# A change to a kernel

A Trainium2 kernel in raw Bass. Each change is traced through the code before it is run; then its result is given, and at the end why.

## The inputs

From the reference program:

~~~python
kernel_name = 'mk_gnn_preln_d4_gnn_r32_3932f2'
~~~

The reference program's inputs, by name, type and shape:

~~~text
x: float32 [50000, 128]
src: int32 [50000]
dst: int32 [50000]
edge_type_8: int32 [50000]
edge_weight: float32 [50000]
L0_gnn_W1: float32 [128, 128]
L0_gnn_b1: float32 [128]
L0_gnn_g1: float32 [128]
L0_gnn_bt1: float32 [128]
L0_gnn_We1: float32 [256, 128]
L0_gnn_be1: float32 [128]
L0_gnn_We2: float32 [128, 1]
L0_gnn_be2: float32 [1]
L0_gnn_Wn1: float32 [128, 128]
L0_gnn_bn1: float32 [128]
L0_gnn_Wn2: float32 [128, 1]
L0_gnn_bn2: float32 [1]
L0_gnn_Wg: float32 [256, 128]
L0_gnn_bg: float32 [128]
L0_gnn_g2: float32 [128]
L0_gnn_bt2: float32 [128]
L1_gnn_W: float32 [128, 128]
L1_gnn_b: float32 [128]
L1_gnn_alpha: float32 []
L2_gnn_W1l: float32 [128, 256]
L2_gnn_W1r: float32 [128, 256]
L2_gnn_b1: float32 [256]
L2_gnn_bn_gamma: float32 [256]
L2_gnn_bn_beta: float32 [256]
L2_gnn_bn_mean: float32 [256]
L2_gnn_bn_var: float32 [256]
L2_gnn_W2l: float32 [256, 128]
L2_gnn_W2r: float32 [256, 128]
L2_gnn_b2: float32 [128]
L3_gnn_weight: float32 [8, 128, 128]
L3_gnn_self_loop_weight: float32 [128, 128]
L3_gnn_bias: float32 [128]
~~~

## The kernel

This version passes the check below. Parts that the changes do not touch are left out, as marked.

~~~python
from contextlib import ExitStack
import concourse.bass as bass
from concourse import mybir
F32 = mybir.dt.float32
I32 = mybir.dt.int32
U8 = mybir.dt.uint8
ALU = mybir.AluOpType
ACT = mybir.ActivationFunctionType
AX_X = mybir.AxisListType.X
P = 128
D = 128
Q = 4
GROUP = P * Q
N = 50000
E = 50000
NG = -(-N // GROUP)
LAST_P = (N - (NG - 1) * GROUP) // Q
EG = -(-E // GROUP)
U4 = 4
SCATTER_LAG = 6
LIST_LEAD = 3
STEPS = -(-(EG + SCATTER_LAG) // U4)
FIRST = 3
HEAD = 3
EMORE = STEPS * U4 + LIST_LEAD
NB = -(-NG // U4)
AW = D + 1
XW = D + 2
NOWHERE = 1 << 20
EPS = 1e-5
ROOT_START = 0x5F3759DF
class Group:
    def __init__(self, number, slot, turn, parts, reverse=False):
        self.n, self.slot, self.turn, self.parts = number, slot, turn, parts
        self.half = slot % 2
        self.row = ((NG - 1) * GROUP + number * -GROUP) if reverse else number * GROUP
class Step:
    def __init__(self, i, h, unroll, groups, nodes=True, reverse=False):
        self.i, self.h, self.unroll, self.groups = i, h, unroll, groups
        self.nodes, self.reverse = nodes, reverse
    def at(self, lag):
        k = self.h - lag
        n = self.i * self.unroll + k
        if isinstance(n, int) and not 0 <= n < self.groups:
            return None
        short = self.nodes and isinstance(n, int) and n == (0 if self.reverse else NG - 1)
        return Group(n, k % self.unroll, self.i + k // self.unroll, LAST_P if short else P, self.reverse)
def pipeline(eng, body, depth, unroll, groups):
    first = -(-(depth + unroll) // unroll)
    last = (groups - 1) // unroll
    for t in range(first * unroll):
        body(Step(t // unroll, t % unroll, unroll, groups))
    with eng.Fori(first, last) as i:
        for h in range(unroll):
            body(Step(i, h, unroll, groups))
    for t in range(last * unroll, groups + depth):
        body(Step(t // unroll, t % unroll, unroll, groups))
def done(eng, sem, g):
    eng.wait_ge(sem, g.n + 1)
def free(eng, sem, g, slots):
    if isinstance(g.n, int) and g.n < slots:
        return
    eng.wait_ge(sem, g.n + (1 - slots))
def landed(eng, sems, g, dmas=1):
    eng.wait_ge(sems[g.slot], g.turn * (16 * dmas) + 16 * dmas)
def drained(eng, sems, g, dmas=1):
    if isinstance(g.turn, int) and g.turn == 0:
        return
    eng.wait_ge(sems[g.slot], g.turn * (16 * dmas))
class Phase:
    def __init__(self, nc, name):
        self.nc, self.name, self.stack, self.held = nc, name, ExitStack(), []
    def __enter__(self):
        self.stack.__enter__()
        return self
    def __exit__(self, *a):
        self.stack.__exit__(*a)
        if a[0] is None and self.held:
            self.nc.clear_and_free_semaphores(self.held)
            self.nc.all_engine_barrier()
    def sb(self, name, shape, dt=F32):
        return self.stack.enter_context(self.nc.sbuf_tensor(f"{self.name}_{name}", shape, dt))
    def ps(self, name, shape=(P, Q * P)):
        return self.stack.enter_context(self.nc.psum_tensor(f"{self.name}_{name}", list(shape), F32))
    def sem(self, name):
        self.held.append(self.nc.alloc_semaphore(f"{self.name}_{name}"))
        return self.held[-1]
    def sems(self, name, n):
        return [self.sem(f"{name}{k}") for k in range(n)]
    def block(self):
        return self.stack.enter_context(self.nc.Block())
def q4(ap, w=P):
    return ap.rearrange("p (q w) -> p q w", w=w)
def nodes(table, g, lo=0, hi=None):
    w = table.shape[1]
    hi = w if hi is None else hi
    rows = table[bass.ds(g.row, g.parts * Q), lo:hi]
    return rows.rearrange("(p q) w -> p q w", q=Q)
def at_list(g):
    return g.n * -1 + (EMORE - 1)
def over_q(ap, parts):
    return ap[0:parts, :].unsqueeze(1).to_broadcast([parts, Q, ap.shape[1]])
def over_w(ap, parts, w=D):
    return ap[0:parts].unsqueeze(2).to_broadcast([parts, Q, w])
def hold(eng, passed):
    eng.sem_inc(passed, 1)
def statistics(dve, tile, sums, mv, parts, inc, g, passed):
    for q in range(Q):
        last = dve.bn_stats(sums[0:parts, q, :], tile[0:parts, q, 0:D])
    last.then_inc(inc, 1)
    done(dve, inc, g)
    hold(dve, passed)
    for q in range(Q):
        last = dve.bn_aggr(mv[0:parts, q, :], sums[0:parts, q, :])
    return last
def setup_phase(nc, a, c, s):
    with Phase(nc, "setup") as ph:
        ones = EG
        tail = E - (EG - 1) * GROUP
        dst = ph.sb("dst", [ones, GROUP], I32)
        prev = ph.sb("prev", [ones, GROUP], I32)
        nxt = ph.sb("nxt", [ones, GROUP], I32)
        srci = ph.sb("srci", [ones, GROUP], I32)
        typi = ph.sb("typi", [ones, GROUP], I32)
        same = ph.sb("same", [ones, GROUP])
        same8 = ph.sb("same8", [ones, GROUP], U8)
        typ8 = ph.sb("typ8", [ones, GROUP], U8)
        ends = ph.sb("ends", [ones, GROUP])
        no_marks = ph.sb("no_marks", [EMORE - EG, 2 * GROUP], U8)
        borders = ph.sb("borders", [ones, NB])
        bordi = ph.sb("bordi", [ones, NB], I32)
        group_in = ph.sb("group_in", [ones, NB])
        needi = ph.sb("needi", [1, NB], I32)
        lists = [ph.sb(n, [ones, GROUP]) for n in ("src", "dstf", "scat", "ew", "count")]
        src, dstf, scat, ew, count = lists
        whole = ph.sb("whole", [ones, GROUP])
        zero = ph.sb("zero", [ones, GROUP])
        onef = ph.sb("onef", [ones, GROUP])
        carry = ph.sb("carry", [1, 3, P])
        carryc = ph.sb("carryc", [ones, 1])
        w1t = ph.sb("w1t", [P, D])
        bn = ph.sb("bn", [P, 4, 2])
        pT = ph.ps("pT", (P, 512))
        pR = ph.ps("pR", (P, 512))
        pW = ph.ps("pW", (P, 512))
        fill = ph.sem("fill")
# ... lines 147 to 184 left out
        for half in range(2):
            loads.append((c["bns"][:, 2 + half:3 + half],
                          a["L2_gnn_b1"][half * P:(half + 1) * P].rearrange("(n a) -> n a", a=1)))
        def edge_list(eng, tile, v, shift=0):
            n = 0
            lo = 1 if shift < 0 else 0
            if lo:
                eng.dma_start(tile[0:1, 1:GROUP], row(v[0:GROUP - 1])).then_inc(edges, 16)
                n += 1
            full = v[lo * GROUP + shift:(EG - 1) * GROUP + shift].rearrange("(p j) -> p j", j=GROUP)
            eng.dma_start(tile[lo:EG - 1, :], full).then_inc(edges, 16)
            cut = max(shift, 0)
            eng.dma_start(tile[EG - 1:EG, 0:tail - cut],
                          row(v[(EG - 1) * GROUP + shift:E + shift - cut])).then_inc(edges, 16)
            return n + 2
        n_edge_dmas = 2 * 5 + 3
        @block.sync
        def _(sp):
            sp.wait_ge(fill, 6)
            n = edge_list(sp, dst, a["dst"]) + edge_list(sp, prev, a["dst"], -1)
            n += edge_list(sp, nxt, a["dst"], 1) + edge_list(sp, srci, a["src"])
            n += edge_list(sp, typi, a["edge_type_8"]) + edge_list(sp, ew, a["edge_weight"])
            assert n == n_edge_dmas
            for out, in_ in loads:
                sp.dma_start(out, in_, allow_slow_non_contiguous=True).then_inc(weights, 16)
            sp.wait_ge(conv, 2)
            sp.dma_start(s["marks"][EMORE - EG:EMORE, 0:GROUP], same8[:, :]).then_inc(tables, 16)
            sp.dma_start(s["marks"][EMORE - EG:EMORE, GROUP:2 * GROUP], typ8[:, :]).then_inc(tables, 16)
            sp.dma_start(s["marks"][0:EMORE - EG, :], no_marks[:, :]).then_inc(tables, 16)
            sp.wait_ge(tables, 48)
            sp.wait_ge(weights, 16 * len(loads))
        @block.gpsimd
        def _(pl):
            pl.memset(c["ident"][:, :], 0.0).then_inc(pool, 1)
            pl.memset(c["power"][:, :], -0.5)
            pl.memset(c["eps"][:, :], EPS)
            pl.memset(c["zeros"][:, :, :], 0.0)
            pl.memset(onef[:, :], 1.0)
            pl.iota(bordi[:, :], [[-U4 * GROUP, NB]], base=(NG - U4) * GROUP, channel_multiplier=0)
            pl.memset(zero[:, :], 0.0).then_inc(pool, 1)
            pl.wait_ge(pool, 2)
            pl.affine_select(out=c["ident"][:, :], in_=c["ident"][:, :], compare_op=ALU.not_equal, fill=1.0,
                             base=0, pattern=[[-1, P]], channel_multiplier=1).then_inc(pool, 1)
            pl.wait_ge(weights, 16 * len(loads))
            pl.tensor_scalar(bn[:, 3, :], bn[:, 3, :], EPS, None, ALU.add).then_inc(pool, 1)
            pl.wait_ge(pool, 4)
            pl.tensor_tensor(bn[:, 3, :], bn[:, 3, :], c["power"][:, 0:2], ALU.pow).then_inc(pool, 1)
            pl.wait_ge(pool, 5)
            pl.tensor_tensor(c["bns"][:, 0:2], bn[:, 0, :], bn[:, 3, :], ALU.mult).then_inc(pool, 1)
            pl.tensor_tensor(bn[:, 2, :], c["bns"][:, 2:4], bn[:, 2, :], ALU.subtract).then_inc(pool, 1)
            pl.wait_ge(pool, 7)
            pl.tensor_tensor(bn[:, 2, :], bn[:, 2, :], c["bns"][:, 0:2], ALU.mult).then_inc(pool, 1)
            pl.wait_ge(pool, 8)
            pl.tensor_tensor(c["bns"][:, 2:4], bn[:, 2, :], bn[:, 1, :], ALU.add).then_inc(pool, 1)
        @block.vector
        def _(dve):
            steps = [0]
            def step(ins):
                steps[0] += 1
                ins.then_inc(chain, 1)
                dve.wait_ge(chain, steps[0])
            dve.memset(dst[:, :], NOWHERE).then_inc(fill, 1)
            dve.memset(prev[:, :], -1).then_inc(fill, 1)
            dve.memset(nxt[:, :], NOWHERE).then_inc(fill, 1)
            dve.memset(srci[:, :], 0).then_inc(fill, 1)
            dve.memset(typi[:, :], 0).then_inc(fill, 1)
            dve.memset(ew[:, :], 0.0).then_inc(fill, 1)
            dve.memset(no_marks[:, :], 0)
            for k, v in enumerate((0.0, 0.0, float(NOWHERE), 0.0, 0.0)):
                dve.memset(c["lists"][:, k, 0:EMORE - EG, :], v)
            dve.wait_ge(edges, 16 * n_edge_dmas)
            step(dve.tensor_tensor(same[:, :], dst[:, :], nxt[:, :], ALU.is_equal))
            dve.tensor_copy(same8[:, :], same[:, :]).then_inc(conv, 1)
            dve.tensor_copy(typ8[:, :], typi[:, :]).then_inc(conv, 1)
            step(dve.tensor_tensor(ends[:, :], dst[:, :], prev[:, :], ALU.is_equal))
            step(dve.tensor_scalar(ends[:, :], ends[:, :], float(NOWHERE), None, ALU.mult))
            step(dve.tensor_tensor(scat[:, :], ends[:, :], dst[:, :], ALU.add))
            step(dve.tensor_copy(src[:, :], srci[:, :]))
            step(dve.tensor_scalar(dstf[:, :], dst[:, :], float(N - 1), None, ALU.min))
            dve.wait_ge(pool, 2)
            step(dve.tensor_tensor_scan(count[:, ::-1], same[:, ::-1], onef[:, :], 0.0, ALU.mult, ALU.add))
            step(dve.tensor_tensor_scan(whole[:, ::-1], same[:, ::-1], zero[:, :], 1.0, ALU.mult, ALU.add))
            dve.wait_ge(pe, 1)
            step(dve.tensor_copy(carry[0:1, 0, 0:EG], pR[0:1, 0:EG]))
            step(dve.tensor_copy(carry[0:1, 1, 0:EG], pR[0:1, P:P + EG]))
            step(dve.memset(carry[0:1, 2, EG - 1:EG], 0.0))
            step(dve.tensor_tensor_scan(carry[0:1, 2, EG - 2::-1], carry[0:1, 1, EG - 1:0:-1], carry[0:1, 0, EG - 1:0:-1],
                                        0.0, ALU.mult, ALU.add))
            dve.wait_ge(pe, 2)
            step(dve.tensor_copy(carryc[:, :], pR[0:EG, 2 * P:2 * P + 1]))
            step(dve.scalar_tensor_tensor(count[:, :], whole[:, :], carryc[:, :], count[:, :],
                                          ALU.mult, ALU.add))
            for k, name in enumerate(("src", "dst", "scat", "ew", "count")):
                dve.wait_ge(pe, 3 + k)
                dve.tensor_copy(c["lists"][:, k, EMORE - EG:EMORE, :].rearrange("p g q -> p q g"),
                                pT[:, 0:4 * EG].rearrange("p (q g) -> p q g", g=EG)).then_inc(moved, 1)
            dve.wait_ge(weights, 16 * len(loads))
            dve.tensor_scalar(c["ab"][:, :], c["ab"][:, :], c["alpha"][:, 0:1], None, ALU.mult).then_inc(chain, 1)
            dve.wait_ge(pe, 8)
            dve.tensor_copy(c["W1T"][:, :], pW[:, 0:D]).then_inc(chain, 1)
            dve.tensor_copy(borders[:, :], bordi[:, :])
            dve.drain()
            dve.tensor_scalar(group_in[:, :], borders[:, :], dstf[:, GROUP - 1:GROUP], None, ALU.is_le).then_inc(chain, 1)
            dve.wait_ge(pe, 9)
            dve.tensor_scalar(needi[:, :], pW[0:1, D:D + NB], float(SCATTER_LAG + U4 - 1), None, ALU.add)
            dve.drain()
            dve.tensor_scalar(c["need"][:, 0, :], needi[:, :], 2, None, ALU.arith_shift_right)
            dve.drain()
            dve.tensor_scalar(c["need"][:, 0, :], c["need"][:, 0, :], float(FIRST), None, ALU.max)
            dve.drain()
            for behind in (1, 2):
                dve.tensor_scalar(c["need"][:, behind, :], c["need"][:, 0, :], float(-behind),
                                  float(16 * Q), ALU.add, ALU.mult)
        @block.tensor
        def _(te):
            te.wait_ge(pool, 3)
            te.wait_ge(chain, 8)
            te.transpose(pR[0:1, 0:EG], count[:, 0:1], c["ident"][0:EG, 0:EG])
            te.transpose(pR[0:1, P:P + EG], whole[:, 0:1], c["ident"][0:EG, 0:EG]).then_inc(pe, 1)
            te.wait_ge(chain, 12)
            te.transpose(pR[0:EG, 2 * P:2 * P + 1], carry[0:1, 2, 0:EG], c["ident"][0:1, 0:1]).then_inc(pe, 1)
            te.wait_ge(chain, 14)
            for k, v in enumerate(lists):
                if k:
                    te.wait_ge(moved, k)
                for q in range(Q):
                    ins = te.transpose(pT[:, q * EG:(q + 1) * EG], v[:, q * P:(q + 1) * P],
                                       c["ident"][0:EG, 0:EG])
                ins.then_inc(pe, 1)
            te.wait_ge(weights, 16 * len(loads))
            te.transpose(pW[:, 0:D], w1t[:, :], c["ident"][:, :]).then_inc(pe, 1)
            te.wait_ge(chain, 17)
            te.matmul(pW[0:1, D:D + NB], onef[:, 0:1], group_in[:, :], start=True, stop=True).then_inc(pe, 1)
def enter_phase(nc, a, c, s):
    with Phase(nc, "enter") as ph:
        U = 4
# ... lines 321 to 334 left out
        py = [ph.ps(f"py{k}") for k in range(2)]
# ... lines 336 to 347 left out
        h0T_done = ph.sem("h0T_done")
        lin_done = ph.sem("lin_done")
        y_done = ph.sem("y_done")
        yn_done = ph.sem("yn_done")
        ynt_done = ph.sem("ynt_done")
        hT_done = ph.sem("hT_done")
        outs_done = ph.sem("outs_done")
        h_moved = ph.sem("h_moved")
        p_moved = ph.sem("p_moved")
        q_moved = ph.sem("q_moved")
        passed = ph.sem("passed")
        block = ph.block()
        DEPTH = 11
        @block.sync
        def _(sp):
            def body(t):
                if g := t.at(0):
                    free(sp, h0_done, g, U)
                    sp.dma_start(x[0:g.parts, g.slot], nodes(a["x"], g)).then_inc(loaded[g.slot], 16)
                    z = nodes(s["sums"], g)
                    sp.dma_start(z, c["zeros"][0:g.parts]).then_inc(cleared, 16)
                if g := t.at(11):
                    done(sp, h_moved, g)
                    done(sp, p_moved, g)
                    sp.dma_start(nodes(s["node0"], g), hp[0:g.parts, g.slot]).then_inc(stored[g.slot], 16)
                    done(sp, q_moved, g)
                    sp.dma_start(nodes(s["nodeq"], g), hq[0:g.parts, g.slot]).then_inc(stored[g.slot], 16)
            pipeline(sp, body, DEPTH, U, NG)
            sp.wait_ge(cleared, 16 * NG)
            for k in range(U):
                sp.wait_ge(stored[k], 32 * len(range(k, NG, U)))
        def stats(dve, g, k, tile, passed):
            free(dve, mv_done[k], g, 1)
            last = statistics(dve, tile[:, g.slot], sums[:, k], mv[:, k, g.slot], g.parts,
                              sums_done[k], g, passed)
            last.then_inc(mv_done[k], 1)
        def scales(dve, g, k):
            done(dve, rs_done[k], g)
            dve.scalar_tensor_tensor(nb[0:g.parts, k, g.slot], mv[0:g.parts, k, g.slot, :, 0], -1.0,
                                     rs[0:g.parts, k, g.slot], ALU.mult, ALU.mult).then_inc(nb_done[k], 1)
        @block.vector
        def _(dve):
            def body(t):
                if g := t.at(10):
                    done(dve, outs_done, g)
                    drained(dve, stored, g, 2)
                    dve.tensor_tensor(hp[0:g.parts, g.slot, :, D:2 * D], q4(pbk[1][0:g.parts, :]),
                                      over_q(c["be1"], g.parts), ALU.add).then_inc(p_moved, 1)
                if g := t.at(3):
                    done(dve, h0t_done, g)
                    free(dve, lin_done, g, U)
                    dve.tensor_copy(cut(h0T[:, g.slot, :], g), cut(ph0[g.half][:, :], g)).then_inc(h0T_done, 1)
                if g := t.at(5):
                    done(dve, lin_done, g)
                    free(dve, yn_done, g, U)
                    dve.tensor_tensor(y[0:g.parts, g.slot], q4(py[g.half][0:g.parts, :]),
                                      over_q(c["b1"], g.parts), ALU.add).then_inc(y_done, 1)
                if g := t.at(0):
                    landed(dve, loaded, g)
                    free(dve, h0_done, g, U)
                    stats(dve, g, 0, x, passed)
                if g := t.at(5):
                    done(dve, y_done, g)
                    stats(dve, g, 1, y, passed)
                if g := t.at(0):
                    scales(dve, g, 0)
                if g := t.at(5):
                    scales(dve, g, 1)
            pipeline(dve, body, DEPTH, U, NG)
        @block.gpsimd
        def _(pl):
            def deviation(g, k):
                done(pl, mv_done[k], g)
                pl.tensor_tensor(ve[0:g.parts, k, g.slot], mv[0:g.parts, k, g.slot, :, 1], c["eps"][0:g.parts, :],
                                 ALU.add).then_inc(ve_done[k], 1)
                done(pl, ve_done[k], g)
                pl.tensor_tensor(rs[0:g.parts, k, g.slot], ve[0:g.parts, k, g.slot],
                                 c["power"][0:g.parts, :], ALU.pow).then_inc(rs_done[k], 1)
            def body(t):
                if g := t.at(0):
                    deviation(g, 0)
                if g := t.at(5):
                    deviation(g, 1)
            pipeline(pl, body, DEPTH, U, NG)
        @block.scalar
        def _(act):
            def body(t):
                if g := t.at(10):
                    done(act, outs_done, g)
                    drained(act, stored, g, 2)
                    act.activation(hp[0:g.parts, g.slot, :, 0:D], q4(pbk[0][0:g.parts, :]),
                                   ACT.Copy).then_inc(h_moved, 1)
                    act.activation(hq[0:g.parts, g.slot], q4(pbk[2][0:g.parts, :]),
                                   ACT.Copy).then_inc(q_moved, 1)
                if g := t.at(8):
                    done(act, ynt_done, g)
                    free(act, outs_done, g, U)
                    act.activation(cut(hT[:, g.slot, :], g), cut(pyT[:, :], g), ACT.Relu,
                                   bias=c["bt1"][:, 0:1], scale=c["g1"][:, 0:1]).then_inc(hT_done, 1)
                if g := t.at(6):
                    done(act, nb_done[1], g)
                    free(act, ynt_done, g, U)
                    for q in range(Q):
                        last = act.activation(yn[0:g.parts, g.slot, q], y[0:g.parts, g.slot, q], ACT.Identity,
                                              bias=nb[0:g.parts, 1, g.slot, q:q + 1],
                                              scale=rs[0:g.parts, 1, g.slot, q:q + 1])
                    last.then_inc(yn_done, 1)
                if g := t.at(1):
                    done(act, nb_done[0], g)
                    free(act, h0t_done, g, U)
                    for q in range(Q):
                        last = act.activation(h0[0:g.parts, g.slot, q], x[0:g.parts, g.slot, q], ACT.Relu,
                                              bias=nb[0:g.parts, 0, g.slot, q:q + 1],
                                              scale=rs[0:g.parts, 0, g.slot, q:q + 1])
                    last.then_inc(h0_done, 1)
            pipeline(act, body, DEPTH, U, NG)
        @block.tensor
        def _(te):
            def body(t):
                if g := t.at(2):
                    done(te, h0_done, g)
                    free(te, h0T_done, g, 2)
                    transposes(te, ph0[g.half], h0, g, c).then_inc(h0t_done, 1)
                if g := t.at(4):
                    done(te, h0T_done, g)
                    free(te, y_done, g, 2)
                    for q in range(Q):
                        last = te.matmul(py[g.half][0:g.parts, q * P:(q + 1) * P],
                                         h0T[:, g.slot, q * P:q * P + g.parts], c["W1"][:, :],
                                         start=True, stop=True)
                    last.then_inc(lin_done, 1)
                if g := t.at(7):
                    done(te, yn_done, g)
                    free(te, hT_done, g, 1)
                    transposes(te, pyT, yn, g, c).then_inc(ynt_done, 1)
                if g := t.at(9):
                    done(te, hT_done, g)
                    free(te, h_moved, g, 1)
                    free(te, p_moved, g, 1)
                    free(te, q_moved, g, 1)
                    for q in range(Q):
                        part = hT[:, g.slot, q * P:q * P + g.parts]
                        te.transpose(pbk[0][0:g.parts, q * P:(q + 1) * P], part, c["ident"][:, :])
                        te.matmul(pbk[1][0:g.parts, q * P:(q + 1) * P], part, c["We1"][:, 0, :],
                                  start=True, stop=True)
                        last = te.matmul(pbk[2][0:g.parts, q * P:(q + 1) * P], part, c["We1"][:, 1, :],
                                         start=True, stop=True)
                    last.then_inc(outs_done, 1)
            pipeline(te, body, DEPTH, U, NG)
class Layer:
    def __init__(self, nc, ph, a, c, s, kind, slots_pm, slots_pr):
        self.nc, self.ph, self.a, self.c, self.s, self.kind = nc, ph, a, c, s, kind
# ... lines 500 to 511 left out
        sb, sem = ph.sb, ph.sem
        self.marks = sb("marks", [P, U4, 2, GROUP], U8)
        self.gi = sb("gi", [P, U4, 2, Q], I32)
        self.si = sb("si", [P, U4, Q], I32)
        self.got = sb("got", [P, U4, Q, width])
        if self.attend:
            self.gotq = sb("gotq", [P, U4, Q, D])
            self.z = sb("z", [P, Q, D])
            self.z2 = sb("z2", [P, Q, D])
            self.score = sb("score", [P, 2, Q])
            self.att = sb("att", [P, 2, Q])
# ... lines 523 to 536 left out
        self.score_done = sem("score_done")
        self.att_done = sem("att_done")
# ... lines 539 to 551 left out
    def column(self, g, k):
        return self.c["lists"][:, k, bass.ds(at_list(g), 1), :].rearrange("p g q -> p (g q)")
    def edges_pool(self, pl, t, limit):
        if g := t.at(0):
# ... lines 556 to 563 left out
            for q in range(Q):
                pl.indirect_dma_start(
                    out=self.got[:, g.slot, q], out_offset=None, in_=self.s[self.table][:, :],
                    in_offset=bass.IndirectOffsetOnAxis(ap=self.gi[:, g.slot, 0, q:q + 1], axis=0),
                    bounds_check=limit, oob_is_err=False).then_inc(self.gathered[g.slot], 16)
                if self.attend:
                    pl.indirect_dma_start(
                        out=self.gotq[:, g.slot, q], out_offset=None, in_=self.s["nodeq"][:, :],
                        in_offset=bass.IndirectOffsetOnAxis(ap=self.gi[:, g.slot, 1, q:q + 1], axis=0),
                        bounds_check=limit, oob_is_err=False).then_inc(self.gathered[g.slot], 16)
        if g := t.at(SCATTER_LAG):
# ... lines 575 to 577 left out
            for q in range(Q):
                pl.indirect_dma_start(
                    out=self.s["sums"][:, :],
                    out_offset=bass.IndirectOffsetOnAxis(ap=self.si[:, g.slot, q:q + 1], axis=0),
                    in_=self.row[:, g.slot, q], in_offset=None,
                    bounds_check=limit, oob_is_err=False).then_inc(self.scattered[g.slot], 16)
    def rows_to_gather(self, dve, g):
        dve.tensor_copy(self.gi[:, g.slot], self.c["lists"][:, 0:2, bass.ds(at_list(g), 1), :]
                        .rearrange("p k g q -> p k (g q)")).then_inc(self.gi_done, 1)
    def edges_vector(self, dve, t):
        if g := t.at(-LIST_LEAD):
            drained(dve, self.gathered, g, self.gathers)
            hold(dve, self.passed)
            self.rows_to_gather(dve, g)
        if self.attend and (g := t.at(1)):
            landed(dve, self.gathered, g, self.gathers)
            dve.tensor_tensor(self.z[:, :, :], self.got[:, g.slot, :, D:2 * D], self.gotq[:, g.slot], ALU.add)
            dve.drain()
            for q in range(Q):
                dve.scalar_tensor_tensor(self.z2[:, q], self.z[:, q], 0.0, self.c["We2"][:, :],
                                         ALU.max, ALU.mult)
            dve.drain()
            free(dve, self.att_done, g, 2)
            dve.tensor_reduce(self.score[:, g.half], self.z2[:, :, :], AX_X, ALU.add).then_inc(self.score_done, 1)
        if self.weigh and (g := t.at(2)):
            done(dve, self.relu_done, g)
            free(dve, self.msgt_done, g, 2)
            hold(dve, self.passed)
            dve.tensor_tensor(self.msg[:, g.half], self.act[:, g.half], over_w(self.column(g, 3), P),
                              ALU.mult).then_inc(self.msg_done, 1)
        if self.rel and (g := t.at(3)):
            done(dve, self.ehT_done, g)
            landed(dve, self.marked, g)
            for r in range(self.R):
                before = g.n * self.R + (r + 1 - self.MK)
                if not (isinstance(before, int) and before < 1):
                    dve.wait_ge(self.prod_done, before)
                dve.scalar_tensor_tensor(self.mk[:, r % self.MK], self.marks[:, g.slot, 1, :], float(r),
                                         self.hT[:, g.half], ALU.is_equal, ALU.mult).then_inc(self.mask_done, 1)
        if g := t.at(self.scan_lag):
            if self.rel:
# ... lines 619 to 626 left out
            dve.tensor_tensor_scan(self.run[:, g.half, ::-1], self.marks[:, g.slot, 0, ::-1],
                                   self.pm[g.half % len(self.pm)][:, ::-1], start,
                                   ALU.mult, ALU.add).then_inc(self.run_done, 1)
            drained(dve, self.scattered, g, Q)
            hold(dve, self.passed)
            dve.tensor_copy(self.row[:, g.slot, :, D], self.column(g, 4))
            dve.tensor_copy(self.si[:, g.slot], self.column(g, 2)).then_inc(self.si_done, 1)
    def edges_scalar(self, act, t):
        if g := t.at(1):
            free(act, self.run_done, g, U4)
            kinds = 2 if self.rel else 1
            marks = self.s["marks"][bass.ds(at_list(g), 1), 0:kinds * GROUP]
            act.dma_start(self.marks[:, g.slot, 0:kinds, :].rearrange("p k j -> p (k j)"),
                          marks.to_broadcast([P, kinds * GROUP])).then_inc(self.marked[g.slot], 16)
        if self.attend and (g := t.at(2)):
            done(act, self.score_done, g)
            free(act, self.msg_done, g, 2)
            act.activation(self.att[:, g.half], self.score[:, g.half], ACT.Sigmoid,
                           bias=self.c["be2"][:, 0:1]).then_inc(self.att_done, 1)
            done(act, self.att_done, g)
            free(act, self.msgt_done, g, 2)
# ... lines 648 to 701 left out
    def order(self, eng, edge_step, node_step):
        def edges(i, h):
            edge_step(Step(i, h, U4, U4 * STEPS + LIST_LEAD, nodes=False))
        def node(b, h):
            node_step(Step(b, h, U4, NG, reverse=True))
        for i in range(FIRST):
            for h in range(U4):
                edges(i, h)
        count = eng.alloc_register(f"{self.ph.name}_{self.nc.make_name('blocks')}")
        eng.reg_mov(count, FIRST)
        def more(b=None):
            i = eng.snap(count)
            for h in range(U4):
                edges(i, h)
                if b is not None:
                    node(b, h)
            eng.reg_add(count, count, 1)
        def block(b):
            need = eng.value_load(self.c["need"][0:1, 0, bass.ds(b, 1)], min_val=FIRST, max_val=STEPS)
            with eng.While(lambda: eng.snap(count) < need):
                more()
            with eng.If(eng.snap(count) < STEPS):
                more(b)
            with eng.Else():
                for h in range(U4):
                    node(b, h)
        for b in range(HEAD):
            block(b)
        with eng.Fori(HEAD, NB - 1) as b:
            block(b)
        with eng.While(lambda: eng.snap(count) < STEPS):
            more()
        for b in (NB - 1, NB):
            for h in range(U4):
                node(b, h)
    def order_sync(self, sp, load, store):
        def block(b):
            if isinstance(b, int) and b == NB - 1:
                at_end = [(STEPS - behind) * (16 * Q) for behind in (1, 2)]
            else:
                at_end = [sp.value_load(self.c["need"][0:1, behind, bass.ds(b, 1)], min_val=16 * Q,
                                        max_val=(STEPS - behind) * 16 * Q) for behind in (1, 2)]
            for k in range(U4):
                sp.wait_ge(self.scattered[k], at_end[0 if k < U4 - SCATTER_LAG % U4 else 1])
            steps(b)
        def steps(b):
            for h in range(U4):
                t = Step(b, h, U4, NG, reverse=True)
                if g := t.at(0):
                    load(sp, g)
                store(sp, t)
        for b in range(HEAD):
            block(b)
        with sp.Fori(HEAD, NB - 1) as b:
            block(b)
        block(NB - 1)
        steps(NB)
    def end_vector(self, dve):
        for k in range(U4):
            dve.wait_ge(self.gathered[k], 16 * self.gathers * STEPS)
    def end_pool(self, pl):
        for k in range(U4):
            behind = 1 if k < U4 - SCATTER_LAG % U4 else 2
            pl.wait_ge(self.gathered[k], 16 * self.gathers * STEPS)
            pl.wait_ge(self.scattered[k], 16 * Q * (STEPS - behind))
    def end_scalar(self, act):
        for k in range(U4):
            act.wait_ge(self.marked[k], 16 * len(range(k, U4 * STEPS - 1, U4)))
def columns(groups):
    slots = sorted(g.slot for g in groups)
    return slots[0], slots[-1] + 1
class Nodes:
    def __init__(self, ph, c, s, loads, state=None):
        self.c, self.s, self.loads, self.state = c, s, loads, state
        self.loaded = ph.sems("loaded", U4)
# ... lines 777 to 780 left out
        self.half = ph.sb("half", [P, U4 * Q])
# ... lines 782 to 786 left out
    def load(self, sp, g, readers):
        for sem in readers:
            free(sp, sem, g, U4)
        for tile, table, w in self.loads:
            sp.dma_start(tile[0:g.parts, g.slot], nodes(table, g, 0, w)).then_inc(self.loaded[g.slot], 16)
    def ready(self, eng, g):
        landed(eng, self.loaded, g, len(self.loads))
    def statistics(self, dve, tile, g):
        for q in range(Q):
            dve.bn_stats(self.sums[0:g.parts, q, :], tile[0:g.parts, g.slot, q, 0:D])
        dve.drain()
        for q in range(Q):
            dve.bn_aggr(self.mv[0:g.parts, g.slot, q, :], self.sums[0:g.parts, q, :])
        dve.drain()
    def scales(self, dve, rs, nb, groups):
        lo, hi = columns(groups)
        mv = self.mv[:, lo:hi].rearrange("p u q k -> p (u q) k")
        ve, half, root = (tile[:, lo * Q:hi * Q] for tile in (self.ve, self.half, self.root))
        dve.tensor_scalar(ve, mv[:, :, 1], EPS, None, ALU.add)
        dve.drain()
        dve.tensor_scalar(half.bitcast(I32), ve.bitcast(I32), 1, None, ALU.arith_shift_right)
        dve.drain()
        dve.tensor_scalar(root.bitcast(I32), half.bitcast(I32), -1.0, float(ROOT_START), ALU.mult, ALU.add)
        dve.drain()
        for k in range(3):
            dve.tensor_tensor(half, root, root, ALU.mult)
            dve.drain()
            dve.scalar_tensor_tensor(half, ve, -0.5, half, ALU.mult, ALU.mult)
            dve.drain()
            dve.scalar_tensor_tensor(rs if k == 2 else root, half, 1.5, root, ALU.add, ALU.mult)
            dve.drain()
        return dve.scalar_tensor_tensor(nb, mv[:, :, 0], -1.0, rs, ALU.mult, ALU.mult)
    def finish(self, dve, groups):
        lo, hi = columns(groups)
        xo = self.xo[:, lo:hi].rearrange("p u q w -> p (u q) w")
        self.scales(dve, xo[:, :, D], xo[:, :, D + 1], groups).then_inc(self.nb_done, 1)
    def store_state(self, sp, t, groups):
        if groups:
            sp.wait_ge(self.nb_done, t.i)
        for g in groups:
            sp.dma_start(nodes(self.state, g), self.xo[0:g.parts, g.slot]).then_inc(self.stored[g.slot], 16)
    def end_sync(self, sp, stores=1):
        for k in range(U4):
            sp.wait_ge(self.stored[k], 16 * stores * len(range(k, NG, U4)))
def due(t, h, lag):
    return [g for k in range(lag + 3, lag - 1, -1) if (g := t.at(k))] if t.h == h else []
def mean_scales(dve, cnt, rd, ag, g):
    dve.tensor_scalar(cnt[0:g.parts, g.slot], ag[0:g.parts, g.slot, :, D], 1.0, None, ALU.max)
    dve.drain()
    return dve.reciprocal(rd[0:g.parts, g.slot], cnt[0:g.parts, g.slot])
def cut(flat, g):
    return q4(flat)[:, :, 0:g.parts]
def transposes(te, out, tile, g, c):
    for q in range(Q):
        last = te.transpose(out[:, q * P:q * P + g.parts], tile[0:g.parts, g.slot, q, 0:D],
                            c["ident"][0:g.parts, 0:g.parts])
    return last
def normed(act, out, x, g):
    for q in range(Q):
        last = act.activation(out[0:g.parts, g.slot, q], x[0:g.parts, g.slot, q, 0:D], ACT.Relu,
                              bias=x[0:g.parts, g.slot, q, D + 1:D + 2], scale=x[0:g.parts, g.slot, q, D:D + 1])
    return last
# ... lines 849 to 851 left out
    def _(sp):
        layer.order_sync(sp, lambda sp, g: nd.load(sp, g, readers), store)
        nd.end_sync(sp, n_stores)
    @block.gpsimd
    def _(pl):
        limit = pl.to_reg(N - 1)
        layer.order(pl, lambda t: layer.edges_pool(pl, t, limit), lambda t: None)
        layer.end_pool(pl)
    @block.vector
    def _(dve):
        dve.memset(nd.mv[:, :, :, :], 0.0)
        for n in range(LIST_LEAD):
            layer.rows_to_gather(dve, Group(n, n, 0, P))
        layer.order(dve, lambda t: layer.edges_vector(dve, t), lambda t: vector_step(dve, t))
        layer.end_vector(dve)
    @block.scalar
    def _(act):
        layer.order(act, lambda t: layer.edges_scalar(act, t), lambda t: scalar_step(act, t))
        layer.end_scalar(act)
    @block.tensor
    def _(te):
        layer.order(te, lambda t: layer.edges_tensor(te, t), lambda t: tensor_step(te, t))
def attend_layer(nc, a, c, s):
    with Phase(nc, "attend") as ph:
# ... lines 876 to 932 left out
        def vector_step(dve, t):
            if groups := due(t, 0, 3):
                for g in groups:
# ... lines 936 to 940 left out
                    dve.tensor_tensor(nd.xo[0:p, g.slot, :, 0:D], df[0:p, g.slot], xb[0:p, g.slot],
                                      ALU.add).then_inc(nd.x_done, 1)
                    dve.drain()
                    nd.statistics(dve, nd.xo, g)
                nd.finish(dve, groups)
                dve.drain()
            if g := t.at(2):
# ... lines 948 to 953 left out
                dve.tensor_tensor(df[0:p, g.slot], q4(pgt[0:p, :]), df[0:p, g.slot],
                                  ALU.mult).then_inc(mix_done, 1)
                dve.drain()
                dve.tensor_tensor(df[0:p, g.slot], df[0:p, g.slot], h[0:p, g.slot], ALU.add).then_inc(hn_done, 1)
                dve.drain()
                nd.statistics(dve, df, g)
            if groups := due(t, U4 - 1, 2):
                lo, hi = columns(groups)
                nd.scales(dve, rs[:, lo * Q:hi * Q], nb[:, lo * Q:hi * Q], groups).then_inc(scales_done, 1)
        run_layer(layer, nd, block, (hn_done, ht_done), lambda sp, t: nd.store_state(sp, t, due(t, 2, 5)),
                  (tensor_step, scalar_step, vector_step))
def weigh_layer(nc, a, c, s):
    with Phase(nc, "weigh") as ph:
# ... lines 967 to 994 left out
        def scalar_step(act, t):
            if g := t.at(0):
                nd.ready(act, g)
                free(act, nd.x_done, g, U4)
                normed(act, h, x, g).then_inc(h_done, 1)
                done(act, agt_done, g)
                free(act, lin_done, g, 2)
                act.activation(cut(agT[:, g.half, :], g), cut(paT[g.half][:, :], g),
                               ACT.Copy).then_inc(agT_done, 1)
        def vector_step(dve, t):
            if g := t.at(1):
# ... lines 1006 to 1012 left out
                dve.tensor_tensor(v[0:p, g.slot], q4(pv[g.half][0:p, :]), over_w(rda[:, g.slot], p),
                                  ALU.mult).then_inc(v_done, 1)
                done(dve, h_done, g)
                dve.tensor_tensor(h[0:p, g.slot], h[0:p, g.slot], x[0:p, g.slot, :, 0:D], ALU.add)
# ... lines 1017 to 1020 left out
                dve.tensor_tensor(nd.xo[0:p, g.slot, :, 0:D], v[0:p, g.slot], h[0:p, g.slot],
                                  ALU.add).then_inc(nd.x_done, 1)
                dve.drain()
                nd.statistics(dve, nd.xo, g)
# ... lines 1025 to 1028 left out
def sage_layer(nc, a, c, s):
    with Phase(nc, "norm") as ph:
# ... lines 1031 to 1099 left out
        def vector_step(dve, t):
            if g := t.at(0):
# ... lines 1102 to 1106 left out
                dve.tensor_tensor(am[0:p, g.slot], ag[0:p, g.slot, :, 0:D], over_w(rd[:, g.slot], p),
                                  ALU.mult).then_inc(am_done, 1)
            if g := t.at(2):
                p = g.parts
                done(dve, h_done, g)
                dve.tensor_tensor(x[0:p, g.slot, :, 0:D], x[0:p, g.slot, :, 0:D], over_q(c["b2"], p), ALU.add)
            if g := t.at(3):
# ... lines 1114 to 1116 left out
                dve.tensor_tensor(part[0:p, g.slot], q4(po[1][0:p, :]), x[0:p, g.slot, :, 0:D],
                                  ALU.add).then_inc(part_done, 1)
            if g := t.at(1):
                done(dve, t_done, g)
                free(dve, pre1_done, g, 2)
                dve.tensor_copy(cut(agT[:, g.half, :], g), cut(paT[:, :], g)).then_inc(agT_done, 1)
        def store(sp, t):
            if g := t.at(4):
                done(sp, mix_done, g)
                sp.dma_start(nodes(s["mix"], g), mix[0:g.parts, g.slot]).then_inc(nd.stored[g.slot], 16)
                done(sp, part_done, g)
                sp.dma_start(nodes(s["part"], g), part[0:g.parts, g.slot]).then_inc(nd.stored[g.slot], 16)
# ... lines 1129 to 1155 left out
def relate_layer(nc, a, c, s):
    with Phase(nc, "relate") as ph:
# ... lines 1158 to 1182 left out
        def scalar_step(act, t):
            if g := t.at(0):
                nd.ready(act, g)
                free(act, ht_done, g, U4)
                normed(act, h, x, g).then_inc(h_done, 1)
            if g := t.at(1):
                done(act, ht_done, g)
                free(act, lin_done, g, 2)
                act.activation(cut(hT[:, g.half, :], g), cut(phT[g.half][:, :], g), ACT.Copy).then_inc(hT_done, 1)
        def vector_step(dve, t):
# ... lines 1193 to 1197 left out
            if g := t.at(3):
                p = g.parts
                done(dve, lin_done, g)
                dve.tensor_tensor(ag[0:p, g.slot, :, 0:D], q4(pv[g.half][0:p, :]), ag[0:p, g.slot, :, 0:D],
                                  ALU.add).then_inc(v_done, 1)
                dve.drain()
                drained(dve, nd.stored, g)
                dve.scalar_tensor_tensor(o[0:p, g.slot], ag[0:p, g.slot, :, 0:D], 0.0, x[0:p, g.slot, :, 0:D],
                                         ALU.max, ALU.add).then_inc(o_done, 1)
        def store(sp, t):
            if g := t.at(5):
                done(sp, o_done, g)
                sp.dma_start(nodes(s["out"], g), o[0:g.parts, g.slot]).then_inc(nd.stored[g.slot], 16)
        run_layer(layer, nd, block, (h_done, o_done), store, (tensor_step, scalar_step, vector_step))
def build(nc, a, out):
    s = {"out": out}
    for name, rows, w in (("node0", N, 2 * D), ("nodeq", N, D), ("sums", N, AW), ("state0", N, XW),
                          ("state1", N, XW), ("mix", N, D), ("part", N, D)):
        s[name] = nc.dram_tensor(f"t_{name}", (rows, w), F32).ap()
    s["marks"] = nc.dram_tensor("t_marks", (EMORE, 2 * GROUP), U8).ap()
    with Phase(nc, "const") as ph:
        c = {n: ph.sb(n, [P, D]) for n in ("ident", "W1", "W1T", "Wself", "b1", "be1", "g2", "bt2", "ab", "b2",
                                           "b3", "We2")}
        c |= {n: ph.sb(n, [P, 1]) for n in ("g1", "bt1", "bg", "be2", "alpha")}
        c["We1"] = ph.sb("We1", [P, 2, D])
        c["Wg"] = ph.sb("Wg", [P, 2, D])
        c["W1l"] = ph.sb("W1l", [P, 2 * D])
        c["W1r"] = ph.sb("W1r", [P, 2 * D])
        c["W2"] = ph.sb("W2", [P, 2, 2 * D])
        c["Wrel"] = ph.sb("Wrel", [P, 8, D])
        c["bns"] = ph.sb("bns", [P, 4])
        c["eps"] = ph.sb("eps", [P, Q])
        c["power"] = ph.sb("power", [P, Q])
        c["zeros"] = ph.sb("zeros", [P, Q, AW])
        c["lists"] = ph.sb("lists", [P, 5, EMORE, Q])
        c["need"] = ph.sb("need", [1, 3, NB], I32)
        setup_phase(nc, a, c, s)
        enter_phase(nc, a, c, s)
        attend_layer(nc, a, c, s)
        weigh_layer(nc, a, c, s)
        sage_layer(nc, a, c, s)
        close_layer(nc, a, c, s)
        relate_layer(nc, a, c, s)
def kernel(**inputs):
    import numpy as _np
    import concourse.bacc as _bacc
    from concourse import mybir as _mybir
    from concourse.bass_utils import run_bass_kernel_spmd as _run
    nc = _bacc.Bacc("TRN2", target_bir_lowering=False, num_devices=1)
    arrays, aps = {}, {}
    unused = ("L0_gnn_Wn1", "L0_gnn_bn1", "L0_gnn_Wn2", "L0_gnn_bn2")
    for name in inputs:
# ... lines 1250 to 1255 left out
        aps[name] = nc.dram_tensor(f"in_{name}_dram", v.shape, _mybir.dt.from_np(v.dtype), kind="ExternalInput").ap()
    out = nc.dram_tensor("out_0_dram", (N, D), _mybir.dt.float32, kind="ExternalOutput").ap()
# ... lines 1258 to 1261 left out
~~~

## The check

Each version is built for the chip and then run in the instruction-level simulator with its race detector on. The run must end, and the outputs must be finite and agree with the reference within bounds. A version can fail by a data race, a semaphore race, a deadlock, NaN or inf, wrong values, a read of memory that it has not written, or a refusal by the build. The simulator fills memory that was never written with NaN and refuses most reads of bytes that still belong to an earlier tile.

## Change 1, to the kernel above

~~~diff
--- before.py
+++ after.py
@@ -131,6 +131,8 @@
         bordi = ph.sb("bordi", [ones, NB], I32)
         group_in = ph.sb("group_in", [ones, NB])
         needi = ph.sb("needi", [1, NB], I32)
+        pace = ph.sb("pace", [1, NB], I32)
+        least = ph.sb("least", [1, NB], I32)
         lists = [ph.sb(n, [ones, GROUP]) for n in ("src", "dstf", "scat", "ew", "count")]
         src, dstf, scat, ew, count = lists
         whole = ph.sb("whole", [ones, GROUP])
@@ -221,6 +223,7 @@
             pl.memset(c["zeros"][:, :, :], 0.0)
             pl.memset(onef[:, :], 1.0)
             pl.iota(bordi[:, :], [[-U4 * GROUP, NB]], base=(NG - U4) * GROUP, channel_multiplier=0)
+            pl.iota(least[:, :], [[1, NB]], base=FIRST, channel_multiplier=0)
             pl.memset(zero[:, :], 0.0).then_inc(pool, 1)
             pl.wait_ge(pool, 2)
             pl.affine_select(out=c["ident"][:, :], in_=c["ident"][:, :], compare_op=ALU.not_equal, fill=1.0,
@@ -295,6 +298,12 @@
             for behind in (1, 2):
                 dve.tensor_scalar(c["need"][:, behind, :], c["need"][:, 0, :], float(-behind),
                                   float(16 * Q), ALU.add, ALU.mult)
+            dve.tensor_copy(pace[:, 0:NB - 1], c["need"][:, 0, 1:NB])
+            dve.memset(pace[:, NB - 1:NB], float(STEPS))
+            dve.drain()
+            dve.tensor_tensor(pace[:, :], pace[:, :], least[:, :], ALU.max)
+            dve.drain()
+            dve.tensor_scalar(c["need"][:, 3, :], pace[:, :], float(STEPS), None, ALU.min)
         @block.tensor
         def _(te):
             te.wait_ge(pool, 3)
@@ -357,7 +366,7 @@
         q_moved = ph.sem("q_moved")
         passed = ph.sem("passed")
         block = ph.block()
-        DEPTH = 11
+        DEPTH = 13
         @block.sync
         def _(sp):
             def body(t):
@@ -366,7 +375,7 @@
                     sp.dma_start(x[0:g.parts, g.slot], nodes(a["x"], g)).then_inc(loaded[g.slot], 16)
                     z = nodes(s["sums"], g)
                     sp.dma_start(z, c["zeros"][0:g.parts]).then_inc(cleared, 16)
-                if g := t.at(11):
+                if g := t.at(13):
                     done(sp, h_moved, g)
                     done(sp, p_moved, g)
                     sp.dma_start(nodes(s["node0"], g), hp[0:g.parts, g.slot]).then_inc(stored[g.slot], 16)
@@ -388,16 +397,20 @@
         @block.vector
         def _(dve):
             def body(t):
-                if g := t.at(10):
+                if g := t.at(7):
+                    scales(dve, g, 1)
+                if g := t.at(1):
+                    scales(dve, g, 0)
+                if g := t.at(12):
                     done(dve, outs_done, g)
                     drained(dve, stored, g, 2)
                     dve.tensor_tensor(hp[0:g.parts, g.slot, :, D:2 * D], q4(pbk[1][0:g.parts, :]),
                                       over_q(c["be1"], g.parts), ALU.add).then_inc(p_moved, 1)
-                if g := t.at(3):
+                if g := t.at(4):
                     done(dve, h0t_done, g)
                     free(dve, lin_done, g, U)
                     dve.tensor_copy(cut(h0T[:, g.slot, :], g), cut(ph0[g.half][:, :], g)).then_inc(h0T_done, 1)
-                if g := t.at(5):
+                if g := t.at(6):
                     done(dve, lin_done, g)
                     free(dve, yn_done, g, U)
                     dve.tensor_tensor(y[0:g.parts, g.slot], q4(py[g.half][0:g.parts, :]),
@@ -406,13 +419,9 @@
                     landed(dve, loaded, g)
                     free(dve, h0_done, g, U)
                     stats(dve, g, 0, x, passed)
-                if g := t.at(5):
+                if g := t.at(6):
                     done(dve, y_done, g)
                     stats(dve, g, 1, y, passed)
-                if g := t.at(0):
-                    scales(dve, g, 0)
-                if g := t.at(5):
-                    scales(dve, g, 1)
             pipeline(dve, body, DEPTH, U, NG)
         @block.gpsimd
         def _(pl):
@@ -426,25 +435,25 @@
             def body(t):
                 if g := t.at(0):
                     deviation(g, 0)
-                if g := t.at(5):
+                if g := t.at(6):
                     deviation(g, 1)
             pipeline(pl, body, DEPTH, U, NG)
         @block.scalar
         def _(act):
             def body(t):
-                if g := t.at(10):
+                if g := t.at(12):
                     done(act, outs_done, g)
                     drained(act, stored, g, 2)
                     act.activation(hp[0:g.parts, g.slot, :, 0:D], q4(pbk[0][0:g.parts, :]),
                                    ACT.Copy).then_inc(h_moved, 1)
                     act.activation(hq[0:g.parts, g.slot], q4(pbk[2][0:g.parts, :]),
                                    ACT.Copy).then_inc(q_moved, 1)
-                if g := t.at(8):
+                if g := t.at(10):
                     done(act, ynt_done, g)
                     free(act, outs_done, g, U)
                     act.activation(cut(hT[:, g.slot, :], g), cut(pyT[:, :], g), ACT.Relu,
                                    bias=c["bt1"][:, 0:1], scale=c["g1"][:, 0:1]).then_inc(hT_done, 1)
-                if g := t.at(6):
+                if g := t.at(8):
                     done(act, nb_done[1], g)
                     free(act, ynt_done, g, U)
                     for q in range(Q):
@@ -452,7 +461,7 @@
                                               bias=nb[0:g.parts, 1, g.slot, q:q + 1],
                                               scale=rs[0:g.parts, 1, g.slot, q:q + 1])
                     last.then_inc(yn_done, 1)
-                if g := t.at(1):
+                if g := t.at(2):
                     done(act, nb_done[0], g)
                     free(act, h0t_done, g, U)
                     for q in range(Q):
@@ -464,11 +473,11 @@
         @block.tensor
         def _(te):
             def body(t):
-                if g := t.at(2):
+                if g := t.at(3):
                     done(te, h0_done, g)
                     free(te, h0T_done, g, 2)
                     transposes(te, ph0[g.half], h0, g, c).then_inc(h0t_done, 1)
-                if g := t.at(4):
+                if g := t.at(5):
                     done(te, h0T_done, g)
                     free(te, y_done, g, 2)
                     for q in range(Q):
@@ -476,11 +485,11 @@
                                          h0T[:, g.slot, q * P:q * P + g.parts], c["W1"][:, :],
                                          start=True, stop=True)
                     last.then_inc(lin_done, 1)
-                if g := t.at(7):
+                if g := t.at(9):
                     done(te, yn_done, g)
                     free(te, hT_done, g, 1)
                     transposes(te, pyT, yn, g, c).then_inc(ynt_done, 1)
-                if g := t.at(9):
+                if g := t.at(11):
                     done(te, hT_done, g)
                     free(te, h_moved, g, 1)
                     free(te, p_moved, g, 1)
@@ -593,9 +602,8 @@
             landed(dve, self.gathered, g, self.gathers)
             dve.tensor_tensor(self.z[:, :, :], self.got[:, g.slot, :, D:2 * D], self.gotq[:, g.slot], ALU.add)
             dve.drain()
-            for q in range(Q):
-                dve.scalar_tensor_tensor(self.z2[:, q], self.z[:, q], 0.0, self.c["We2"][:, :],
-                                         ALU.max, ALU.mult)
+            dve.scalar_tensor_tensor(self.z2[:, :, :], self.z[:, :, :], 0.0, over_q(self.c["We2"], P),
+                                     ALU.max, ALU.mult)
             dve.drain()
             free(dve, self.att_done, g, 2)
             dve.tensor_reduce(self.score[:, g.half], self.z2[:, :, :], AX_X, ALU.add).then_inc(self.score_done, 1)
@@ -720,7 +728,8 @@
             need = eng.value_load(self.c["need"][0:1, 0, bass.ds(b, 1)], min_val=FIRST, max_val=STEPS)
             with eng.While(lambda: eng.snap(count) < need):
                 more()
-            with eng.If(eng.snap(count) < STEPS):
+            paced = eng.value_load(self.c["need"][0:1, 3, bass.ds(b, 1)], min_val=FIRST, max_val=STEPS)
+            with eng.If(eng.snap(count) < paced):
                 more(b)
             with eng.Else():
                 for h in range(U4):
@@ -1230,7 +1239,7 @@
         c["power"] = ph.sb("power", [P, Q])
         c["zeros"] = ph.sb("zeros", [P, Q, AW])
         c["lists"] = ph.sb("lists", [P, 5, EMORE, Q])
-        c["need"] = ph.sb("need", [1, 3, NB], I32)
+        c["need"] = ph.sb("need", [1, 4, NB], I32)
         setup_phase(nc, a, c, s)
         enter_phase(nc, a, c, s)
         attend_layer(nc, a, c, s)
~~~

### Trace

1. The diff, hunk by hunk.
- Setup: new I32 tiles `pace`, `least`, each [1, NB].
- GpSimd: `pl.iota(least...)` before the memset that brings `pool` to 2.
- Vector: a copy, memset, max and min that fill `c["need"][:, 3, :]`.
- Enter: `DEPTH` 11 to 13; sync store lag 11 to 13.
- Enter vector: `scales` moved to the top at lags 7 (k=1) and 1 (k=0); lags 10, 3, 5, 5 become 12, 4, 6, 6. Touches `nb`, `rs`, `mv`, `rs_done`, `nb_done`.
- Enter GpSimd 5 to 6; scalar 10, 8, 6, 1 to 12, 10, 8, 2; tensor 2, 4, 7, 9 to 3, 5, 9, 11.
- `edges_vector`: four `z2` instructions become one, with `over_q(We2, P)`.
- `order.block`: `If` compares `count` with `paced`, from `need` row 3.
- `need` grows to [1, 4, NB].

2. Constants. NG = 98, EG = 98, STEPS = ceil(104/4) = 26, NB = 25. `pipeline` with depth 13: first = ceil(17/4) = 5, last = 24. The loop covers steps 20 to 95; the smallest group in it is 20−13 = 7, so `free` targets (n−3) and turns stay positive. The tail runs steps 96 to 110, and lag 13 reaches group 97 at step 110.

3. Is `least` written before the vector engine reads it? The iota carries no increment. It precedes `pl.memset(zero...).then_inc(pool, 1)`, and the vector block has `dve.wait_ge(pool, 2)` well before the max. The Trainium skill's "GPSIMD Engine Reference" states that each core starts its share of the next instruction once it finishes its share of the current one, and that completion needs all eight cores. So `pool` at 2 follows the iota on the one partition. `least` holds 3 to 27.

4. `pace` on the vector engine. The copy reads `need` row 0 after the last `dve.drain()`; the `behind` loop only reads row 0 and writes rows 1 and 2. Copy writes columns 0 to 23, memset column 24: disjoint. A drain stands before the max and another before the min. Row 3 is written once and read by `value_load` only in later phases, behind `all_engine_barrier()` in `Phase.__exit__`. All operands are I32 at partition 0 and below 2^24. `paced[b]` = min(26, max(need[b+1], 3+b)), inside [FIRST, STEPS].

5. Moved `scales`, k=0. At step s the vector engine runs `scales(s−1, 0)` near the top, behind only `scales(s−7, 1)`: `done(dve, rs_done[0], g)`. GpSimd writes `rs` after `done(pl, mv_done[0], g)`, raised by stats in vector step s−1. That wait also covers the read of `mv`. GpSimd step s−1 needs only vector step s−1's stats: no cycle. For k=1, `scales(s−7, 1)` needs stats of group s−7, made at lag 6 in step s−1. Same shape.

6. Slot reuse, k=0, group 8 over group 4 (slot 0). Vector step 8 passes `free(dve, h0_done, g, U)`: `h0_done` ≥ 5, so the scalar engine has finished reading `nb`, `rs` and `x` of group 4. That activation waited on `nb_done[0]` ≥ 5, so `scales(4, 0)` has completed its read of `mv` and `rs`. Then stats overwrites `mv`, GpSimd overwrites `rs`, and step 9 overwrites `nb`. For k=1 `free(dve, yn_done, g, U)` at lag 6 plays the same part before `stats(dve, g, 1, ...)`. Both are closed by those lines.

7. Can the new lags deadlock? A wait is safe when the producer's step is earlier, or the same step without a loop back. Producer step for consumer step s:
- Vector: `outs_done`(s−12) at s−1; `stored`(s−16) at s−3; `h0t_done`(s−4) at s−1; `lin_done`(s−8) at s−3; `lin_done`(s−6) at s−1; `yn_done`(s−10) at s−2; `h0_done`(s−4) at s−2; `loaded`(s) at sync step s.
- Sync step s loads after `h0_done`(s−4) at s−2, before its store; the store needs `h_moved`, `p_moved`, `q_moved`(s−13) at s−1.
- Scalar: `outs_done`(s−12) at s−1; `stored`(s−16) at s−3; `ynt_done`(s−10) at s−1; `outs_done`(s−14) at s−3; `nb_done[1]`(s−8) at s−1; `ynt_done`(s−12) at s−3; `nb_done[0]`(s−2) at s−1; `h0t_done`(s−6) at s−3.
- Tensor: `h0_done`(s−3) at s−1; `h0T_done`(s−5) at s−1; `y_done`(s−7) at s−1; `yn_done`(s−9) at s−1; `hT_done`(s−10) at scalar step s; `hT_done`(s−11) at s−1; the moved trio for s−12 at scalar and vector step s.
Scalar step s needs nothing from tensor step s, and the vector lag-12 block needs only earlier steps. The graph has no cycle. PSUM halves `ph0`, `py` and single tiles `pyT`, `pbk` keep their `free` waits by group number, which do not depend on lags.

8. Fused `z2`. Output and first input are [128, 4, 128]; the second is `We2` [128, 128] broadcast to [128, 4, 128] with step 0 on q. Both SBUF inputs start at partition 0, which meets the same-start rule in the Trainium skill's "VectorE: DVE Perf Modes". The drains before and after remain. Values equal the four-instruction form.

9. Pacing: do all engines run the same steps? The four engines in `order` load the same rows, so `count` moves alike. `need` does not fall with b: borders fall, `group_in` is border ≤ dst, so counts rise; need[0] is at least 3. On exit from block b, `count` ≤ max(need[b], paced[b]); it is at most 26. The final `While` brings it to STEPS, so edge steps 3 to 25 run once each and the totals in `end_vector`, `end_pool`, `end_scalar` hold. Example, b = 23: `paced` = min(26, max(need[24], 26)) = 26, the old test.

10. Does a skipped `more(b)` starve the sync engine? In `order_sync`, block b waits `scattered[k]` for (need−1)·64 for k < 2 and (need−2)·64 for k ≥ 2. With `count` = need, steps 0 to need−1 are issued; scatter group n = 4i+h−6 reaches 4·need−7. For need = 4 that is group 9: slots 0, 1 hold 3 groups (192), slots 2, 3 hold 2 (128). These match, so the `While` alone feeds the wait. Could a scatter depend on the skipped step? Group 9's scatter follows `si_done` at `scan_lag`; those lines are left out. The lag must not exceed 6 for the last groups, which `end_pool` waits on with no later step, so they lie inside the steps already issued.

11. The `Else` branch can now run before `count` reaches STEPS, with node steps and no edge steps between them. Does a node step lean on an edge step for ordering? In the printed vector steps, same-engine dependences carry `dve.drain()` or `done`/`free` waits. One printed exception: sage's lag-2 in-place add on `x` is read at lag 3 a step later, and the lines before that read are left out. The four tail steps for b = 24 and 25 are built without edges and contain both instructions for groups 94 to 97, back to back, so whatever orders them is not an edge step.

12. Weighing. No printed line gives a race, a cycle or a changed value. The riskiest new access is the moved `scales` write of `nb` and read of `rs`/`mv` one step late, closed by `free(dve, h0_done, g, U)` and `free(dve, yn_done, g, U)`. Next is the edge-free `Else` path, partly in left-out lines. The forecast is a pass.

Verdict before the run: it passes the check (chance of passing: 77 in 100).

### Result

The version passed the check.

## Why change 1 passed

A near version failed with a data race:

~~~text
RaceCondition: Single-core race (core 0)
WRITE(attend_z) without proper synchronization with prior op READ(attend_z) which is DVE instruction #2112, but this WRITE is only synchronized with DVE instructions through #2111.
Prior Instruction I-4853 : DVE TensorScalarPtr out=[dt.float32@attend_z2_set:[[512, 128], [1, 128]], dt.float32@attend_score_set:[[8, 128], [1, 1]]] in=[dt.float32@attend_z_set:[[512, 128], [1, 128]], 0, dt.float32@const_We2_set:[[128, 128], [1, 128]]] op0=AluOpType.max reverse0=False op1=AluOpType.mult reverse1=False apply_transpose=False is_tensor_scalar_addr=False is_scalar_tensor_tensor=True is_tensor_tensor_scan=False negate_second_output=False 
[cut]
~~~

From that version to this one:

~~~diff
--- before.py
+++ after.py
@@ -7,4 +7,5 @@
 ALU = mybir.AluOpType
 ACT = mybir.ActivationFunctionType
+AX_X = mybir.AxisListType.X
 P = 128
 D = 128
@@ -602,9 +603,9 @@
             dve.tensor_tensor(self.z[:, :, :], self.got[:, g.slot, :, D:2 * D], self.gotq[:, g.slot], ALU.add)
             dve.drain()
+            dve.scalar_tensor_tensor(self.z2[:, :, :], self.z[:, :, :], 0.0, over_q(self.c["We2"], P),
+                                     ALU.max, ALU.mult)
+            dve.drain()
             free(dve, self.att_done, g, 2)
-            for q in range(Q):
-                last = dve.scalar_tensor_tensor(self.z2[:, q], self.z[:, q], 0.0, self.c["We2"][:, :],
-                                                ALU.max, ALU.mult, accum_out=self.score[:, g.half, q:q + 1])
-            last.then_inc(self.score_done, 1)
+            dve.tensor_reduce(self.score[:, g.half], self.z2[:, :, :], AX_X, ALU.add).then_inc(self.score_done, 1)
         if self.weigh and (g := t.at(2)):
             done(dve, self.relu_done, g)
~~~

The place most exposed was the reuse of `self.z` in `edges_vector`. It has shape [P, Q, D] with no slot index, so every group's `dve.tensor_tensor(self.z[:, :, :], ...)` overwrites what the previous group's `scalar_tensor_tensor` read, on the same engine. The change fuses the four readers into one instruction and keeps the `dve.drain()` after it, as the earlier passing code did. That drain puts the read of `z` ahead of the next group's write. It also puts the write of `z2` ahead of `tensor_reduce`.

The near version folded the sum into `accum_out` and lost that drain. Its message reports WRITE(attend_z) against a prior READ(attend_z), DVE instruction #2112, with the write synchronized only through #2111. The printed reader I-4853 has outputs `attend_z2_set` and `attend_score_set`, matching the `accum_out` form. The writer is not printed; it is likely the next group's add. `last.then_inc(self.score_done, 1)` signals the scalar engine, and no printed vector line waits on it.

The deciding rule comes from the message: queue order on one engine does not order this write after that read; a drain or wait must. The Trainium skill's "VectorE: DVE Perf Modes" measures stale reads for read-after-write; harm from this write-after-read on a chip is not run.

The trace in hindsight. Step 8 decided it: "The drains before and after remain." It did not say that the second drain also guards `z` against the next group's write, the pair the near version's message shows. Step 12 ranked the moved `scales` as riskiest instead.

Step 11 miscounts the tail: `for b in (NB - 1, NB)` with four values of `h` gives eight edge-free steps, 96 to 103, not four, and the lag-2 and lag-3 instructions of groups 94 to 97 span steps 96 to 100. Its conclusion stands.

Steps 10 and 11 rested on left-out lines (`scan_lag`, the wait before the `si_done` scatter, sage's lines before the lag-3 read). The pass settles, for these inputs in the simulator, that `order_sync` was not starved and that whichever `Else` branches ran raised no race.

To carry over. When instructions on one engine are fused or a reduction is folded into `accum_out`, list what each neighbouring `dve.drain()` orders, including the next group's write to a single-buffered input such as `z`.
